# A change to a kernel

A Trainium2 kernel in Tile. Each change is traced through the code before it is run; then its result is given, and at the end why.

## The inputs

From the reference program:

~~~python
kernel_name = 'mk_sandwich_d1_jaxref_r4_06d1b7'
~~~

The reference program's inputs, by name, type and shape:

~~~text
L0_attn_x: float32 [8, 512, 256]
L0_attn_in_proj_w: float32 [1024, 256]
L0_attn_conv_w: float32 [512, 1, 4]
L0_attn_conv_b: float32 [512]
L0_attn_x_proj_w: float32 [33, 512]
L0_attn_dt_proj_w: float32 [512, 1]
L0_attn_dt_proj_b: float32 [512]
L0_attn_A_log: float32 [512, 16]
L0_attn_D: float32 [512]
L0_attn_out_proj_w: float32 [256, 512]
L0_ffn_Wq: float32 [16, 256, 64]
L0_ffn_Wk: float32 [16, 256, 64]
L0_ffn_Wv: float32 [16, 8, 256, 64]
L0_ffn_Wo: float32 [16, 8, 64, 256]
L0_ffn_Wsel_v: float32 [16, 8, 256]
L0_ffn_Wsel_o: float32 [16, 8, 256]
L0_ffn_ln1_g: float32 [256]
L0_ffn_ln1_b: float32 [256]
L0_ffn_ln2_g: float32 [256]
L0_ffn_ln2_b: float32 [256]
L0_ffn_W1: float32 [256, 1024]
L0_ffn_b1: float32 [1024]
L0_ffn_W2: float32 [1024, 256]
L0_ffn_b2: float32 [256]
~~~

## The kernel

This version passes the check below. Parts that the changes do not touch are left out, as marked.

~~~python
import heapq
import math
from contextlib import ExitStack
import concourse.bass as bass
import concourse.tile as tile
from concourse import mybir
from concourse._compat import with_exitstack
from concourse.masks import make_identity
F32 = mybir.dt.float32
AF = mybir.ActivationFunctionType
ALU = mybir.AluOpType
AX = mybir.AxisListType
PSUM = bass.MemoryType.PSUM
P = 128
B, S, D = 8, 512, 256
ND = D // P
NT = S // P
DI, NS, KC = 512, 16, 4
NC = DI // P
NG = 2
H, HP, E, F = 16, 64, 8, 1024
NF = F // P
NROT, BASE = 32, 10000.0
EPS = 1e-5
X0 = 6.5
S0 = 0.99849881774
FAR = 1e30
LEAST = 0.5
NET, FIRST = -9, 0.2
NS_PER_COL = {"tensor_tensor_scan": 2.2, "reciprocal": 6.4, "bn_stats": 1.5}
MANUAL = {mybir.EngineType.PE, mybir.EngineType.DVE, mybir.EngineType.Activation, mybir.EngineType.Pool}
CW, CB, DTB, DD, AL = 0, 4, 5, 6, 7
NCH = AL + NS
class _Norm:
    def __init__(self, nc, vector, const, pool):
        self.nc, self.vector, self.pool = nc, vector, pool
        self.power = const.tile([P, NT], F32, name="minus_half")
        nc.gpsimd.memset(self.power, -0.5)
    def __call__(self, out, rows):
        nc, vector, n = self.nc, self.vector, len(rows)
        st = self.pool.tile([P, n, 6], F32, tag="ln_st", name="ln_st")
        mv = self.pool.tile([P, n, 2], F32, tag="ln_mv", name="ln_mv")
        rs = self.pool.tile([P, n], F32, tag="ln_rs", name="ln_rs")
        for i, r in enumerate(rows):
            vector.bn_stats(st[:, i, :], r)
            vector.bn_aggr(mv[:, i, :], st[:, i, :])
            yield 0.0
        vector.tensor_scalar(rs, mv[:, :, 1], EPS, None, ALU.add)
        nc.gpsimd.tensor_tensor(rs, rs, self.power[:, :n], ALU.pow)
        yield 1.5
        for i, r in enumerate(rows):
            vector.tensor_scalar(
                out[:, i, :], r, mv[:, i, 0:1], rs[:, i : i + 1], ALU.subtract, ALU.mult
            )
            yield 0.1
class _Order:
    def __init__(self):
        self.now, self.n, self.queue, self.rest = 0.0, 0, [], []
        self.here, self.vec = 0.0, 0.0
    def pe(self, us):
        self.now += us
        self.here = self.now
    def vector(self, us):
        self.vec = max(self.vec, self.here) + us
    def after(self, us, do):
        heapq.heappush(self.queue, (self.here + us, self.n, do))
        self.n += 1
    def then(self, us, do):
        heapq.heappush(self.queue, (max(self.here, self.vec) + us, self.n, do))
        self.n += 1
    def start(self, parts, rank, us=0.0):
        self.rest.append([self.here + us, rank, parts])
    def _part(self, r, at):
        self.here, vec = at, self.vec
        wait = next(r[2], None)
        if wait is None:
            self.rest.remove(r)
        else:
            r[0] = max(self.here, self.vec if self.vec > vec else 0.0) + wait
    def run(self, until=None):
        while until is None or not until():
            due = self.queue[0][0] if self.queue else self.now + FAR
            most = min(due, self.now)
            ready = [r for r in self.rest if r[0] <= most]
            if ready and self.vec < most - LEAST + 1e-6:
                r = min(ready, key=lambda r: r[1])
                self._part(r, max(r[0], self.vec))
            elif due <= self.now:
                self.here = due
                heapq.heappop(self.queue)[2]()
            else:
                self.here = self.now
                if until is None:
                    return
                times = [max(r[0], self.vec + LEAST) for r in self.rest] + [due]
                self.now = self.here = min(times)
class _Vector:
    def __init__(self, engine, order):
        self.engine, self.order = engine, order
    def __getattr__(self, name):
        def traced(*args, **kw):
            cols = max(math.prod(a.shape[1:]) for a in args if hasattr(a, "shape"))
            self.order.vector(0.1 + NS_PER_COL.get(name, 1.13) * 1e-3 * cols)
            return getattr(self.engine, name)(*args, **kw)
        return traced
@with_exitstack
def kernel_body(
# ... lines 108 to 126 left out
):
    nc = tc.nc
    const = ctx.enter_context(tc.tile_pool(name="const", bufs=1))
    small = ctx.enter_context(tc.tile_pool(name="small", bufs=3))
    ident = const.tile([P, P], F32, name="ident")
    make_identity(nc, ident)
    order_of = _Order()
    vector = _Vector(nc.vector, order_of)
    norm = _Norm(nc, vector, const, small)
    args = (x, m_in, m_chan, m_x, m_dt, m_out, wqk, wv, wo, wsel, w1, b1, w2, rows, rope, turn)
    _layers(tc, ident, order_of, vector, norm, *args, out)
def _layers(
    tc, ident, order_of, vector, norm, x, m_in, m_chan, m_x, m_dt, m_out, wqk, wv, wo, wsel, w1,
    b1, w2, rows, rope, turn, out,
):
    nc = tc.nc
    with ExitStack() as ctx:
        pool = lambda name, bufs, **kw: ctx.enter_context(tc.tile_pool(name=name, bufs=bufs, **kw))
        const = pool("const1", 1)
        wpool = pool("weights", 2)
        seq = pool("seq", 2)
        big = pool("big", 7)
        half = pool("half", 5)
        work = pool("work", 2)
        one = pool("one", 1)
        step = pool("step", 2)
        small = pool("small1", 4)
        psum = pool("psum", 3, space=PSUM)
        psum_a = pool("psum_a", 1, space=PSUM)
        x1_d = [tc.dram_tile([P, NT, D], F32, name=f"x1_d_{b}") for b in range(B)]
        go_d = [tc.dram_tile([H * E, S], F32, name=f"go_d_{b}") for b in range(B)]
        bc_d = [tc.dram_tile([2 * NS + 1, S], F32, name=f"bc_d_{b}") for b in range(B)]
        sz_d = [tc.dram_tile([NC // 2, P, 2, S], F32, name=f"sz_d_{b}") for b in range(B)]
        wqk_d = [tc.dram_tile([P, 2, ND, P], F32, name=f"wqk_d_{i}") for i in range(H // 2)]
        chan = const.tile([P, NC, NCH], F32, name="chan")
        w_x = const.tile([P, NC, 2 * NS + 1], F32, name="w_x")
        w_dt = const.tile([P, NC], F32, name="w_dt")
        decay = const.tile([P, NC, NS], F32, name="decay")
        w_sel = const.tile([P, ND, 2 * H * E], F32, name="w_sel")
        angle = const.tile([P, 2, 1, S], F32, name="angle")
        sign = const.tile([P, 1], F32, name="sign")
        b1_t = const.tile([P, NF], F32, name="b1_t")
        rows_t = const.tile([P, 4, D], F32, name="rows_t")
        g1, o1, g2, o2 = (rows_t[:, i : i + 1, :].to_broadcast([P, NT, D]) for i in range(4))
        order = const.tile([P, E], F32, name="order")
        for e in range(E):
            nc.gpsimd.memset(order[:, e : e + 1], float(E - e))
        def first_constants():
            nc.sync.dma_start(out=chan, in_=m_chan)
            nc.sync.dma_start(out=w_x, in_=m_x)
            nc.sync.dma_start(out=w_dt, in_=m_dt.rearrange("o (m p) -> p (o m)", p=P))
            nc.scalar.activation(decay, chan[:, :, AL : AL + NS], AF.Exp)
            nc.scalar.mul(decay, decay, -1.0)
        def later_constants():
            nc.sync.dma_start(out=w_sel, in_=wsel)
            nc.sync.dma_start(out=angle[:, :, 0, :], in_=rope)
            half_turn = half.tile([P, P], F32, tag="half", name="half_turn")
            nc.sync.dma_start(out=half_turn, in_=turn)
            nc.sync.dma_start(out=b1_t, in_=b1)
            nc.sync.dma_start(
                out=rows_t.rearrange("p r d -> p (r d)"),
                in_=rows[:, : 4 * D].to_broadcast([P, 4 * D]),
            )
            yield 8.0
            vector.tensor_reduce(sign, half_turn, AX.X, ALU.add)
            vector.tensor_scalar(angle[:, 1, 0, :], angle[:, 1, 0, :], sign, None, ALU.mult)
            for i in range(H // 2):
                w = wpool.tile([P, 2, ND, P], F32, tag="wqk", name=f"wqk_s_{i}")
                nc.sync.dma_start(out=w, in_=wqk[i])
                yield 6.0
                nc.scalar.mul(w[:, 0], w[:, 0], HP**-0.5)
                nc.sync.dma_start(out=wqk_d[i], in_=w)
        def banks(name):
            return psum.tile([P, 2, S], F32, tag="mm", name=name)
        def to_features(to, frm, name):
            ps = banks(f"ps_tr_{name}")
            for c in range(ND):
                for t in range(NT):
                    nc.tensor.transpose(ps[:, c, bass.ts(t, P)], frm[:, t, bass.ts(c, P)], ident)
            nc.scalar.copy(to, ps)
        das = [const.tile([P, NG, S], F32, name=f"da_{i}") for i in range(2)]
        for da in das:
            nc.gpsimd.memset(da[:, :, 0:1], 0.0)
        n = NT * 2 * H
        state = {}
        pe, after, then = order_of.pe, order_of.after, order_of.then
        def front(b):
            while b > 1 and not (b - 2 in gated and (b < 3 or b - 3 in finished)):
                yield 1.0
            xin = big.tile([P, NT, D], F32, tag="big", name=f"xin_{b}")
            nc.sync.dma_start(out=xin, in_=x[b].rearrange("(t p) d -> p t d", p=P))
            xn = big.tile([P, NT, D], F32, tag="big", name=f"xn_m_{b}")
            yield 5.0
            yield from norm(xn, [xin[:, t, :] for t in range(NT)])
            xt = one.tile([P, ND, S], F32, tag="xt_m", name=f"xt_m_{b}")
            to_features(xt, xn, f"m_{b}")
            pe(1.05)
            yield 1.2
            def project(m):
                w = wpool.tile([P, ND, 2 * P], F32, tag="w_m", name=f"w_in_{b}_{m}")
                nc.sync.dma_start(out=w, in_=m_in[:, :, m * P : (m + 2) * P])
                ps = banks(f"ps_in_{b}_{m}")
                for i in range(2):
                    for c in range(ND):
                        nc.tensor.matmul(
                            ps[:, i, :], lhsT=w[:, c, bass.ts(i, P)], rhs=xt[:, c, :],
                            start=(c == 0), stop=(c == ND - 1),
                        )
                pe(3.42)
                return ps
            def gate():
                for m in range(0, NC, 2):
                    ps = project(NC + m)
                    sz = big.tile([P, 2, S], F32, tag="big", name=f"sz_{b}_{m}")
                    nc.scalar.activation(sz, ps, AF.Silu)
                    nc.sync.dma_start(out=sz_d[b][m // 2], in_=sz)
                    yield 1.5
            raw = []
            for m in range(0, NC, 2):
                ps = project(m)
                raw.append(big.tile([P, 2, S], F32, tag="big", name=f"raw_{b}_{m}"))
                nc.scalar.copy(raw[-1], ps)
                yield 1.2
            while b == 1 and 0 not in through:
                yield 1.0
            xs = []
            for m in range(NC):
                if m % 2 == 0:
                    xs.append(big.tile([P, 2, S], F32, tag="big", name=f"xs_{b}_{m}"))
                src, to = raw[m // 2][:, m % 2, :], xs[-1][:, m % 2, :]
                tap = lambda k: chan[:, m, CW + k : CW + k + 1]
                vector.tensor_scalar(
                    to, src, tap(KC - 1), chan[:, m, CB : CB + 1], ALU.mult, ALU.add
                )
                for k in range(KC - 1):
                    yield 0.0
                    late = KC - 1 - k
                    vector.scalar_tensor_tensor(
                        to[:, late:], src[:, : S - late], tap(k), to[:, late:], ALU.mult, ALU.add
                    )
                yield 0.0
            yield 0.1
            for xc in xs:
                nc.scalar.activation(xc, xc, AF.Silu)
            yield 3.6
            px = banks(f"ps_x_{b}")
            for m in range(NC):
                nc.tensor.matmul(
                    px[: 2 * NS + 1, 0, :], lhsT=w_x[:, m, :], rhs=xs[m // 2][:, m % 2, :],
                    start=(m == 0), stop=(m == NC - 1),
                )
            pe(3.42)
            bcd = half.tile([2 * NS + 1, S], F32, tag="half", name=f"bcd_{b}")
            nc.scalar.copy(bcd, px[: 2 * NS + 1, 0, :])
            nc.sync.dma_start(out=bc_d[b], in_=bcd)
            row = half.tile([P, S], F32, tag="half", name=f"row_{b}")
            nc.sync.dma_start(
                out=row, in_=bc_d[b][2 * NS : 2 * NS + 1, :].to_broadcast([P, S])
            )
            yield 1.0
            if b:
                yield from gate()
            yield 2.0
            us, lns = [], []
            for m in range(0, NC, 2):
                u = big.tile([P, 2, S], F32, tag="big", name=f"u_{b}_{m}")
                for i in range(2):
                    nc.scalar.activation(u[:, i, :], row, AF.Abs, **step_size(m + i))
                yield 1.4
                nc.scalar.activation(u, u, AF.Exp, scale=-1.0)
                us.append(u)
                yield 1.1
            for u in us:
                m = 2 * len(lns)
                ln = big.tile([P, 2, S], F32, tag="big", name=f"ln_{b}_{m}")
                lns.append(ln)
                nc.scalar.activation(ln, u, AF.Ln, bias=1.0)
                yield 2.4
                for i in range(2):
                    w = half.tile([P, S], F32, tag="half", name=f"w_{b}_{m + i}")
# ... lines 307 to 311 left out
                yield 0.0
            prepared[b] = xs, lns, row
            if b == 0:
                yield 9.0
                yield from gate()
        def step_size(m):
            return dict(scale=w_dt[:, m : m + 1], bias=chan[:, m, DTB : DTB + 1])
        def mamba(b):
            while b not in prepared or (b and b - 1 not in scanned):
                yield 0.5
            xs, lns, row = prepared[b]
            dt = one.tile([P, NC, S], F32, tag="dt", name=f"dt_{b}")
            dtx = one.tile([P, NC, S], F32, tag="dtx", name=f"dtx_{b}")
            for m in range(NC):
                nc.scalar.activation(dt[:, m, :], row, AF.Relu, **step_size(m))
                if m % 2:
                    yield 1.0
            for m in range(0, NC, 2):
                two = slice(m, m + 2)
                vector.tensor_tensor(dt[:, two], dt[:, two], lns[m // 2], ALU.add)
                yield 0.0
                vector.tensor_tensor(dtx[:, two], dt[:, two], xs[m // 2], ALU.mult)
                yield 0.1
            while b and b - 1 not in through:
                yield 0.5
            xc = one.tile([P, NC, S], F32, tag="xc", name=f"xc_{b}")
            for m in range(NC):
                nc.scalar.mul(xc[:, m, :], xs[m // 2][:, m % 2, :], chan[:, m, DD : DD + 1])
            def decays(k):
                g, m = k // NC * NG, k % NC
                for j in range(NG):
                    nc.scalar.activation(
                        das[k % 2][:, j, 1:S], dt[:, m, 1:S], AF.Exp,
                        scale=decay[:, m, g + j : g + j + 1],
                    )
            def add(k, h, j):
                nc.gpsimd.dma_start(out=xc[:, k % NC, :], in_=h[:, j, :], accum_op=ALU.add)
            scanning.add(b)
            if b + 1 < B:
                order_of.start(front(b + 1), 2 * b - 1 if b else FIRST)
                order_of.start(mamba(b + 1), 2 * (b + 1))
            steps = NS // NG * NC
            decays(0)
            hs = {}
            for k in range(steps):
                g, m = k // NC * NG, k % NC
                if m == 0:
                    bt = step.tile([P, NG, S], F32, tag="bt", name=f"bt_{b}_{g}")
                    ct = step.tile([P, NG, S], F32, tag="ct", name=f"ct_{b}_{g}")
                    for to, r in ((bt, g), (ct, NS + g)):
                        nc.sync.dma_start(
                            out=to.rearrange("p n s -> p (n s)"),
                            in_=bc_d[b][r : r + NG, :].rearrange("n s -> (n s)").unsqueeze(0)
                            .to_broadcast([P, NG * S]),
                        )
                h = hs[k] = step.tile([P, NG, S], F32, tag="h", bufs=4, name=f"h_{b}_{k}")
                vector.tensor_tensor(
                    h, bt, dtx[:, m : m + 1, :].to_broadcast([P, NG, S]), ALU.mult
                )
                if k + 1 < steps:
                    decays(k + 1)
                yield 0.0
                flat = h.rearrange("p n s -> p (n s)")
                vector.tensor_tensor_scan(
                    flat, das[k % 2].rearrange("p n s -> p (n s)"), flat, 0.0, ALU.mult, ALU.add
                )
                if k:
                    add(k - 1, hs[k - 1], 0)
                if k > 1:
                    add(k - 2, hs.pop(k - 2), 1)
                yield 0.0
                vector.tensor_tensor(h, h, ct, ALU.mult)
                yield 0.0
            add(steps - 1, hs[steps - 1], 0)
            add(steps - 2, hs[steps - 2], 1)
            scanned.add(b)
            while 0 < b < B - 1 and b + 1 not in prepared:
                yield 0.5
            sz = []
            for m in range(0, NC, 2):
                sz.append(big.tile([P, 2, S], F32, tag="big", name=f"sz_1_{b}_{m}"))
                nc.sync.dma_start(out=sz[-1], in_=sz_d[b][m // 2])
            xin = big.tile([P, NT, D], F32, tag="big", name=f"xin_1_{b}")
            nc.sync.dma_start(out=xin, in_=x[b].rearrange("(t p) d -> p t d", p=P))
            yield 5.2
            add(steps - 1, hs[steps - 1], 1)
            yield 3.5
            for m in range(0, NC, 2):
                vector.tensor_tensor(xc[:, m : m + 2], xc[:, m : m + 2], sz[m // 2], ALU.mult)
                yield 0.0
            yield 0.1
            w = []
            for m in range(0, NC, 2):
                w.append(wpool.tile([P, 2, D], F32, tag="w_m", name=f"w_out_{b}_{m}"))
                nc.sync.dma_start(out=w[-1], in_=m_out[:, m : m + 2, :])
            po = banks(f"ps_out_{b}").rearrange("p a (t d) -> p (a t) d", d=D)
            for t in range(NT):
                for m in range(NC):
                    nc.tensor.matmul(
                        po[:, t, :], lhsT=xc[:, m, bass.ts(t, P)], rhs=w[m // 2][:, m % 2, :],
                        start=(m == 0), stop=(m == NC - 1),
                    )
                pe(1.71)
                if t == 1:
                    yield 0.0
            through.add(b)
            x1 = big.tile([P, NT, D], F32, tag="big", name=f"x1_{b}")
            nc.scalar.copy(x1, po)
            yield 1.2
            yield from norm(x1, [x1[:, t, :] for t in range(NT)])
            vector.tensor_tensor(x1, x1, xin, ALU.add)
            nc.sync.dma_start(out=x1_d[b], in_=x1)
            yield 0.0
            while b > 1 and b - 2 not in summed:
                yield 1.0
            xn = big.tile([P, NT, D], F32, tag="big", name=f"xn_{b}")
            yield from norm(xn, [x1[:, t, :] for t in range(NT)])
            xt = seq.tile([P, ND, S], F32, tag="xt", name=f"xt_{b}")
            to_features(xt, xn, f"g_{b}")
            pe(1.05)
            yield 1.2
            key = big.tile([P, n, E], F32, tag="big", name=f"key_{b}")
            s = big.tile([P, n, E], F32, tag="big", name=f"s_{b}")
            ps = banks(f"ps_sel_{b}")
            for t in range(NT):
                for c in range(ND):
                    nc.tensor.matmul(
                        ps[:, t // 2, bass.ts(t % 2, 2 * H * E)], lhsT=xt[:, c, bass.ts(t, P)],
                        rhs=w_sel[:, c, :], start=(c == 0), stop=(c == ND - 1),
                    )
            pe(3.42)
            yield 0.1
            flat = ps.rearrange("p a (n e) -> p (a n) e", e=E)
            vector.tensor_scalar(key, flat, X0, None, ALU.min)
            nc.scalar.activation(s, flat, AF.Exp, scale=-1.0)
            yield 2.5
            vector.tensor_scalar(s, s, 1.0, None, ALU.add)
            yield 0.0
            gv = seq.tile([P, NT, H, E], F32, tag="gv", name=f"gv_{b}")
            gt = half.tile([P, NT, H, E], F32, tag="half", name=f"gt_{b}")
            which = "p (t g h) e -> p t g h e"
            def best(g, to):
                mine = lambda tile: tile.rearrange(which, t=NT, g=2)[:, :, g]
                sg, kg = mine(s), mine(key)
                for t in range(NT):
                    vector.reciprocal(sg[:, t], sg[:, t])
                    yield 0.0
                a = half.tile([P, NT, H, E], F32, tag="half", name=f"a_{b}_{g}")
                vector.tensor_scalar(a, sg, S0, 0.0, ALU.subtract, ALU.max)
                yield 0.0
                vector.scalar_tensor_tensor(kg, a, 16.0, kg, ALU.mult, ALU.add)
                yield 0.0
                for k in range(2):
                    hit = half.tile([P, NT, H, E], F32, tag="half", name=f"hit_{b}_{g}_{k}")
                    top = small.tile([P, NT, H], F32, tag="top", bufs=1, name=f"top_{b}_{g}_{k}")
# ... lines 467 to 492 left out
        def heads(b, best, gt):
# ... lines 494 to 501 left out
            go = half.tile([P, S], F32, tag="half", name=f"go_{b}")
# ... lines 503 to 505 left out
        class Pair:
            def __init__(self, b, pair):
                self.b, self.pair, self.id = b, pair, f"{b}_{pair}"
                self.xt, self.gv = state[b]
                self.p, self.og = {}, {}
                self.done = set()
            def need(self, *what):
                order_of.run(lambda: self.done.issuperset(what))
            def project(self):
                w = wpool.tile([P, 2, ND, P], F32, tag="wqk", name=f"wqk_{self.id}")
                nc.sync.dma_start(out=w, in_=wqk_d[self.pair])
                ps = banks(f"ps_qk_{self.id}")
                for i in range(2):
                    for c in range(ND):
                        nc.tensor.matmul(
                            ps[:, i, :], lhsT=w[:, i, c, :], rhs=self.xt[:, c, :],
                            start=(c == 0), stop=(c == ND - 1),
                        )
                pe(3.42)
                after(0.05, lambda: self.turned(ps))
            def turned(self, ps):
                self.sin = work.tile([P, 2, S], F32, tag="ve", name=f"sin_{self.id}")
                vector.tensor_tensor(
                    self.sin, ps, angle[:, 1].to_broadcast([P, 2, S]), ALU.mult
                )
                self.qk = one.tile([P, 2, S], F32, tag="qk", name=f"qk_{self.id}")
                vector.tensor_tensor(
                    self.qk, ps, angle[:, 0].to_broadcast([P, 2, S]), ALU.mult
                )
                then(0.0, self.rotate)
            def rotate(self):
                for j in range(0, P, HP):
                    for to, frm in ((j, j + NROT // 2), (j + NROT // 2, j)):
                        nc.gpsimd.dma_start(
                            out=self.qk[to : to + NROT // 2].rearrange("p i s -> p (i s)"),
                            in_=self.sin[frm : frm + NROT // 2].rearrange("p i s -> p (i s)"),
                            accum_op=ALU.add,
                        )
                self.done.add("qk")
            def scores(self, t):
                self.need("qk")
                if t == 0:
                    self.pt = one.tile([P, 2, NT, S], F32, tag="pt", name=f"pt_{self.id}")
# ... lines 549 to 556 left out
                low = small.tile([P, 2], F32, tag="low", name=f"low_{self.id}_{t}")
                p = self.p[t] = work.tile([P, 2, S], F32, tag="p", name=f"p_{self.id}_{t}")
                total = small.tile([P, 2], F32, tag="total", name=f"total_{self.id}_{t}")
                def lowest():
                    vector.tensor_reduce(low, ps, AX.X, ALU.max, negate=True)
                    then(0.0, exponentials)
                def exponentials():
                    for j in range(2):
                        nc.scalar.activation(
                            p[:, j, :], ps[:, j, :], AF.Exp, bias=low[:, j : j + 1],
                            accum_out=total[:, j : j + 1],
                        )
                    after(2.0, scaled)
                def scaled():
                    vector.reciprocal(total, total)
                    for j in range(2):
                        nc.scalar.mul(p[:, j, :], p[:, j, :], total[:, j : j + 1])
                    self.done.add(("p", t))
# ... lines 575 to 584 left out
                def copied():
                    nc.scalar.copy(
                        self.pt[:, :, :, bass.ts(t, P)], pp.rearrange("p j (i q) -> p j i q", q=P)
                    )
                    self.done.add(("pt", t))
                after(0.05, copied)
            def values(self, k):
                if k == 0:
                    self.v = one.tile([P, 2, NT, HP], F32, tag="v", name=f"v_{self.id}")
                j, t = k // 2, k % 2 * 2
                if t == 0:
                    self.wv = wpool.tile([P, ND, E * HP], F32, tag="wv", name=f"wv_{self.id}_{j}")
# ... lines 597 to 606 left out
            def weighted(self, k, ps):
                j, t = k // 2, k % 2 * 2
                ve = work.tile([P, 2, E, HP], F32, tag="ve", name=f"ve_{self.id}_{k}")
# ... lines 610 to 620 left out
            def attend(self):
# ... lines 622 to 630 left out
                self.o = one.tile([P, 1, S], F32, tag="o", name=f"o_{self.id}")
# ... lines 632 to 634 left out
            def weigh(self, q):
                gb = wpool.tile([P, 2, S], F32, tag="gb", name=f"gb_{self.id}_{q}")
                for j in range(2):
                    r = (2 * self.pair + j) * E + 2 * q
                    nc.sync.dma_start(
                        out=gb[j * HP : j * HP + HP].rearrange("p e s -> p (e s)"),
                        in_=go_d[self.b][r : r + 2, :].rearrange("e s -> (e s)")
                        .unsqueeze(0).to_broadcast([HP, 2 * S]),
                    )
                og = self.og[q] = work.tile([P, 2, S], F32, tag="og", name=f"og_{self.id}_{q}")
                vector.tensor_tensor(og, self.o.to_broadcast([P, 2, S]), gb, ALU.mult)
            def add_output(self, k):
                if self.pair == 0 and k == 0:
                    sums[self.b] = psum_a.tile([P, ND, S], F32, tag="sum", name=f"ps_a_{self.b}")
                pa, q, i = sums[self.b], k // 2, k % 2
                order_of.run(lambda: q in self.og)
                if i == 0:
                    w = self.wo = wpool.tile(
# ... lines 653 to 668 left out
        def feed_forward(b, pa):
            xt, _ = state.pop(b)
            acc = big.tile([P, ND, S], F32, tag="big", name=f"acc_{b}")
# ... lines 672 to 682 left out
            y = big.tile([P, NT, D], F32, tag="big", name=f"y_{b}")
# ... lines 684 to 690 left out
            yt = big.tile([P, ND, S], F32, tag="big", name=f"yt_{b}")
# ... lines 692 to 694 left out
            b2 = half.tile([P, 1, D], F32, tag="half", name=f"b2_{b}")
            nc.sync.dma_start(out=b2[:, 0, :], in_=rows[:, 4 * D :].to_broadcast([P, D]))
            vector.tensor_tensor(y, y, b2.to_broadcast([P, NT, D]), ALU.add)
            for k in range(2):
                w = big.tile([P, ND, F // 2], F32, tag="big", name=f"w1_{b}_{k}")
                nc.sync.dma_start(out=w, in_=w1[:, :, k * F // 2 : (k + 1) * F // 2])
                hid = []
                for f in range(0, NF // 2, 2):
                    ps = banks(f"ps_f1_{b}_{k}_{f}")
                    h = big.tile([P, 2, S], F32, tag="big", name=f"hid_{b}_{k}_{f}")
# ... lines 705 to 719 left out
                w = big.tile([P, NF // 2, D], F32, tag="big", name=f"w2_{b}_{k}")
                nc.sync.dma_start(out=w, in_=w2[:, k * NF // 2 : (k + 1) * NF // 2, :])
                ps = banks(f"ps_f2_{b}_{k}").rearrange("p a (t d) -> p (a t) d", d=D)
                for t in range(NT):
                    for f in range(NF // 2):
# ... lines 725 to 727 left out
                        )
                    pe(1.71)
                    if t == 1:
                        yield 0.0
# ... lines 732 to 734 left out
            z = big.tile([P, NT, D], F32, tag="big", name=f"z_{b}")
            x1 = big.tile([P, NT, D], F32, tag="big", name=f"x1_f_{b}")
            nc.sync.dma_start(out=x1, in_=x1_d[b])
            yield from norm(z, [y[:, t, :] for t in range(NT)])
            vector.tensor_tensor(z, z, g2, ALU.mult)
            yield 0.0
            vector.tensor_tensor(z, z, o2, ALU.add)
# ... lines 742 to 745 left out
            finished.add(b)
        sums, prepared = {}, {}
        scanning, scanned, through, gated, summed, finished = (set() for _ in range(6))
        def follow(b, pair):
            b, pair = (b, pair + 1) if pair + 1 < H // 2 else (b + 1, 0)
            if b < B:
                order_of.run(lambda: b in state)
                pairs[b, pair] = Pair(b, pair)
                pairs[b, pair].project()
        def ahead(n, following):
# ... lines 756 to 758 left out
            ):
                if isinstance(part, int):
                    if last:
                        last.add_output(part)
                elif isinstance(part, str):
                    {"v": n.values, "s": n.scores, "t": n.turn_over}[part[0]](int(part[1]))
                else:
                    part()
                order_of.run()
        last = None
        with tc.manual_schedule(engines=MANUAL):
            first = front(0)
            order_of.start(first, 0, next(first))
            order_of.start(mamba(0), 0)
            first_constants()
            order_of.run(lambda: 0 in scanning)
            order_of.start(later_constants(), NET)
            order_of.run(lambda: 0 in state)
            pairs = {}
            follow(-1, H // 2 - 1)
            for b in range(B):
                for pair in range(H // 2):
                    now = pairs.pop((b, pair))
                    ahead(now, lambda: follow(b, pair))
                    if pair == 0 and b:
                        order_of.start(feed_forward(b - 1, sums[b - 1]), NET)
                    order_of.run(lambda: b in gated)
                    now.attend()
                    order_of.run()
                    last = now
            for k in range(E):
                last.add_output(k)
                order_of.run()
            order_of.start(feed_forward(B - 1, sums[B - 1]), NET)
            order_of.run(lambda: not (order_of.queue or order_of.rest))
def _constants(np):
    half = NROT // 2
    inv = np.float32(BASE) ** (-np.arange(half, dtype=np.float32) / np.float32(half))
    ang = inv[:, None] * np.arange(S, dtype=np.float32)[None, :]
    cos, sin = np.ones((HP, S), np.float32), np.zeros((HP, S), np.float32)
    cos[:NROT] = np.tile(np.cos(ang), (2, 1))
    sin[:NROT] = np.tile(np.sin(ang), (2, 1))
    rope = np.stack([np.tile(cos, (2, 1)), np.tile(sin, (2, 1))], 1)
    turn = np.zeros((P, P), np.float32)
    for h in range(2):
        for i in range(half):
            a, b = h * HP + i, h * HP + half + i
            turn[b, a] = -1.0
            turn[a, b] = 1.0
    return rope, turn
def _laid_out(np, v):
    v = {k: np.asarray(a) for k, a in v.items()}
    m = {k[len("L0_attn_"):]: a for k, a in v.items() if k.startswith("L0_attn_")}
    f = {k[len("L0_ffn_"):]: a for k, a in v.items() if k.startswith("L0_ffn_")}
    def blocks(a):
        return np.moveaxis(a.reshape(-1, P, *a.shape[1:]), 0, 1)
    chan = np.concatenate(
        [m["conv_w"][:, 0, :]] + [m[k][:, None] for k in ("conv_b", "dt_proj_b", "D")] + [m["A_log"]], 1
    )
    x_rows = np.concatenate([m["x_proj_w"][1:], m["x_proj_w"][:1]], 0)
    qk = np.stack([f["Wq"], f["Wk"]], 0).reshape(2, H // 2, 2, ND, P, HP)
    qk = qk.transpose(1, 4, 0, 3, 2, 5).reshape(H // 2, P, 2, ND, P)
    wv = f["Wv"].reshape(H, E, ND, P, HP).transpose(0, 3, 2, 1, 4).reshape(H, P, ND, E * HP)
    wo = f["Wo"].reshape(H, E // 2, P, D).transpose(0, 2, 1, 3)
# ... lines 823 to 842 left out
def kernel(**inputs):
# ... lines 844 to 848 left out
    for name, a in _laid_out(np, inputs).items():
# ... lines 850 to 852 left out
        args.append(nc.dram_tensor(f"in_{name}_dram", a.shape, dt, kind="ExternalInput").ap())
    args.append(nc.dram_tensor("out_dram", (B, S, D), F32, kind="ExternalOutput").ap())
# ... lines 855 to 859 left out
~~~

## The check

Each version is built for the chip and then run in the instruction-level simulator with its race detector on. The run must end, and the outputs must be finite and agree with the reference within bounds. A version can fail by a data race, a semaphore race, a deadlock, NaN or inf, wrong values, a read of memory that it has not written, or a refusal by the build. The simulator fills memory that was never written with NaN and refuses most reads of bytes that still belong to an earlier tile. Tile gives a tile its slot at its first write; tiles of one tag take their slots in the order in which the code first writes them, while other ready work may be reordered; a deadlock over slots is found when the kernel is built.

## Change 1, to the kernel above

~~~diff
--- before.py
+++ after.py
@@ -26,6 +26,7 @@
 S0 = 0.99849881774
 FAR = 1e30
 LEAST = 0.5
+LEAST_FIRST = 0.1
 NET, FIRST = -9, 0.2
 NS_PER_COL = {"tensor_tensor_scan": 2.2, "reciprocal": 6.4, "bn_stats": 1.5}
 MANUAL = {mybir.EngineType.PE, mybir.EngineType.DVE, mybir.EngineType.Activation, mybir.EngineType.Pool}
@@ -57,6 +58,7 @@
     def __init__(self):
         self.now, self.n, self.queue, self.rest = 0.0, 0, [], []
         self.here, self.vec = 0.0, 0.0
+        self.least = LEAST_FIRST
     def pe(self, us):
         self.now += us
         self.here = self.now
@@ -82,7 +84,7 @@
             due = self.queue[0][0] if self.queue else self.now + FAR
             most = min(due, self.now)
             ready = [r for r in self.rest if r[0] <= most]
-            if ready and self.vec < most - LEAST + 1e-6:
+            if ready and self.vec < most - self.least + 1e-6:
                 r = min(ready, key=lambda r: r[1])
                 self._part(r, max(r[0], self.vec))
             elif due <= self.now:
@@ -92,7 +94,7 @@
                 self.here = self.now
                 if until is None:
                     return
-                times = [max(r[0], self.vec + LEAST) for r in self.rest] + [due]
+                times = [max(r[0], self.vec + self.least) for r in self.rest] + [due]
                 self.now = self.here = min(times)
 class _Vector:
     def __init__(self, engine, order):
@@ -162,6 +164,7 @@
         w_x = const.tile([P, NC, 2 * NS + 1], F32, name="w_x")
         w_dt = const.tile([P, NC], F32, name="w_dt")
         decay = const.tile([P, NC, NS], F32, name="decay")
+        b_t = const.tile([P, NT, NS], F32, name="b_t")
         w_sel = const.tile([P, ND, 2 * H * E], F32, name="w_sel")
         angle = const.tile([P, 2, 1, S], F32, name="angle")
         sign = const.tile([P, 1], F32, name="sign")
@@ -213,9 +216,13 @@
         def front(b):
             while b > 1 and not (b - 2 in gated and (b < 3 or b - 3 in finished)):
                 yield 1.0
-            xin = big.tile([P, NT, D], F32, tag="big", name=f"xin_{b}")
+            def tile_for(name, tag):
+                of, tag = (work, tag) if b == 1 else (big, "big")
+                return of.tile([P, 2, S], F32, tag=tag, name=name)
+            as_rows = lambda a: a.rearrange("p i s -> p (i s)").rearrange("p (t d) -> p t d", d=D)
+            xin = as_rows(tile_for(f"xin_{b}", "p"))
             nc.sync.dma_start(out=xin, in_=x[b].rearrange("(t p) d -> p t d", p=P))
-            xn = big.tile([P, NT, D], F32, tag="big", name=f"xn_m_{b}")
+            xn = as_rows(tile_for(f"xn_m_{b}", "p"))
             yield 5.0
             yield from norm(xn, [xin[:, t, :] for t in range(NT)])
             xt = one.tile([P, ND, S], F32, tag="xt_m", name=f"xt_m_{b}")
@@ -244,11 +251,9 @@
             raw = []
             for m in range(0, NC, 2):
                 ps = project(m)
-                raw.append(big.tile([P, 2, S], F32, tag="big", name=f"raw_{b}_{m}"))
+                raw.append(tile_for(f"raw_{b}_{m}", "ve"))
                 nc.scalar.copy(raw[-1], ps)
                 yield 1.2
-            while b == 1 and 0 not in through:
-                yield 1.0
             xs = []
             for m in range(NC):
                 if m % 2 == 0:
@@ -279,17 +284,26 @@
             bcd = half.tile([2 * NS + 1, S], F32, tag="half", name=f"bcd_{b}")
             nc.scalar.copy(bcd, px[: 2 * NS + 1, 0, :])
             nc.sync.dma_start(out=bc_d[b], in_=bcd)
+            if b == 0:
+                pb = banks("ps_b")
+                for t in range(NT):
+                    nc.tensor.transpose(
+                        pb[:, 0, bass.ts(t, NS)], bcd[:NS, bass.ts(t, P)], ident[:NS, :NS]
+                    )
+                nc.scalar.copy(b_t.rearrange("p t n -> p (t n)"), pb[:, 0, : NT * NS])
             row = half.tile([P, S], F32, tag="half", name=f"row_{b}")
             nc.sync.dma_start(
                 out=row, in_=bc_d[b][2 * NS : 2 * NS + 1, :].to_broadcast([P, S])
             )
             yield 1.0
+            while b == 1 and 0 not in scanning:
+                yield 1.0
             if b:
                 yield from gate()
             yield 2.0
             us, lns = [], []
             for m in range(0, NC, 2):
-                u = big.tile([P, 2, S], F32, tag="big", name=f"u_{b}_{m}")
+                u = tile_for(f"u_{b}_{m}", "og")
                 for i in range(2):
                     nc.scalar.activation(u[:, i, :], row, AF.Abs, **step_size(m + i))
                 yield 1.4
@@ -320,8 +334,46 @@
             while b not in prepared or (b and b - 1 not in scanned):
                 yield 0.5
             xs, lns, row = prepared[b]
+            steps = NS // NG * NC
             dt = one.tile([P, NC, S], F32, tag="dt", name=f"dt_{b}")
             dtx = one.tile([P, NC, S], F32, tag="dtx", name=f"dtx_{b}")
+            def decays(k):
+                g, m = k // NC * NG, k % NC
+                for j in range(NG):
+                    nc.scalar.activation(
+                        das[k % 2][:, j, 1:S], dt[:, m, 1:S], AF.Exp,
+                        scale=decay[:, m, g + j : g + j + 1],
+                    )
+            if b == 0:
+                turned = one.tile([P, 2, NT, S], F32, tag="pt", name="dtx_t")[:, 0]
+            ins = {}
+            def turn_inputs(m):
+                ps = banks(f"ps_dtx_{m}").rearrange("p i s -> p (i s)")
+                for t in range(NT):
+                    for i in range(2):
+                        nc.tensor.transpose(
+                            ps[:, bass.ts(2 * t + i, P)], dtx[:, m + i, bass.ts(t, P)], ident
+                        )
+                pe(1.05)
+                nc.scalar.copy(
+                    turned[:, :, m * P : (m + 2) * P], ps.rearrange("p (t c) -> p t c", c=2 * P)
+                )
+            def inputs(k):
+                g, m = k // NC * NG, k % NC
+                if m == 0:
+                    diag = step.tile([P, NT, NG, P], F32, tag="bt", name=f"diag_{g}")
+                    ins["diag"] = diag
+                    for t in range(NT):
+                        for j in range(NG):
+                            nc.scalar.mul(diag[:, t, j, :], ident, b_t[:, t, g + j : g + j + 1])
+                ps = ins[k] = banks(f"ps_u_{k}")
+                for t in range(NT):
+                    for j in range(NG):
+                        nc.tensor.matmul(
+                            ps[:, j, bass.ts(t, P)], lhsT=turned[:, t, bass.ts(m, P)],
+                            rhs=ins["diag"][:, t, j, :], start=True, stop=True,
+                        )
+                pe(1.75)
             for m in range(NC):
                 nc.scalar.activation(dt[:, m, :], row, AF.Relu, **step_size(m))
                 if m % 2:
@@ -332,58 +384,80 @@
                 yield 0.0
                 vector.tensor_tensor(dtx[:, two], dt[:, two], xs[m // 2], ALU.mult)
                 yield 0.1
+                if b == 0:
+                    turn_inputs(m)
             while b and b - 1 not in through:
                 yield 0.5
+            decays(0)
+            if b == 0:
+                inputs(0)
             xc = one.tile([P, NC, S], F32, tag="xc", name=f"xc_{b}")
             for m in range(NC):
                 nc.scalar.mul(xc[:, m, :], xs[m // 2][:, m % 2, :], chan[:, m, DD : DD + 1])
-            def decays(k):
-                g, m = k // NC * NG, k % NC
-                for j in range(NG):
-                    nc.scalar.activation(
-                        das[k % 2][:, j, 1:S], dt[:, m, 1:S], AF.Exp,
-                        scale=decay[:, m, g + j : g + j + 1],
-                    )
-            def add(k, h, j):
-                nc.gpsimd.dma_start(out=xc[:, k % NC, :], in_=h[:, j, :], accum_op=ALU.add)
+            def add(k, j):
+                if 0 <= k < by_dma:
+                    nc.gpsimd.dma_start(
+                        out=xc[:, k % NC, :], in_=hs[k][:, j, :], accum_op=ALU.add
+                    )
+            def add_last(k):
+                m, h = k % NC, hs[k]
+                if m % 2 == 0:
+                    last.append(
+                        banks("ps_y") if m else psum_a.tile([P, 2, S], F32, tag="sum", name="ps_y_0")
+                    )
+                terms = [h[:, j, :] for j in range(NG)] + [xc[:, m, :]]
+                for i, a in enumerate(terms):
+                    nc.tensor.matmul(
+                        last[-1][:, m % 2, :], lhsT=ident, rhs=a,
+                        start=(i == 0), stop=(i == len(terms) - 1),
+                    )
+                pe(2.6)
             scanning.add(b)
             if b + 1 < B:
-                order_of.start(front(b + 1), 2 * b - 1 if b else FIRST)
+                if b:
+                    order_of.start(front(b + 1), 2 * b - 1)
                 order_of.start(mamba(b + 1), 2 * (b + 1))
-            steps = NS // NG * NC
-            decays(0)
-            hs = {}
+            hs, last, by_dma = {}, [], steps if b else steps - NC
             for k in range(steps):
                 g, m = k // NC * NG, k % NC
                 if m == 0:
-                    bt = step.tile([P, NG, S], F32, tag="bt", name=f"bt_{b}_{g}")
                     ct = step.tile([P, NG, S], F32, tag="ct", name=f"ct_{b}_{g}")
-                    for to, r in ((bt, g), (ct, NS + g)):
+                    spread = [(ct, NS + g)]
+                    if b:
+                        bt = step.tile([P, NG, S], F32, tag="bt", name=f"bt_{b}_{g}")
+                        spread.insert(0, (bt, g))
+                    for to, r in spread:
                         nc.sync.dma_start(
                             out=to.rearrange("p n s -> p (n s)"),
                             in_=bc_d[b][r : r + NG, :].rearrange("n s -> (n s)").unsqueeze(0)
                             .to_broadcast([P, NG * S]),
                         )
                 h = hs[k] = step.tile([P, NG, S], F32, tag="h", bufs=4, name=f"h_{b}_{k}")
-                vector.tensor_tensor(
-                    h, bt, dtx[:, m : m + 1, :].to_broadcast([P, NG, S]), ALU.mult
-                )
+                u = h
+                if b:
+                    vector.tensor_tensor(
+                        h, bt, dtx[:, m : m + 1, :].to_broadcast([P, NG, S]), ALU.mult
+                    )
+                else:
+                    u = ins.pop(k)
                 if k + 1 < steps:
                     decays(k + 1)
+                    if b == 0:
+                        inputs(k + 1)
                 yield 0.0
-                flat = h.rearrange("p n s -> p (n s)")
+                flat = lambda a: a.rearrange("p n s -> p (n s)")
                 vector.tensor_tensor_scan(
-                    flat, das[k % 2].rearrange("p n s -> p (n s)"), flat, 0.0, ALU.mult, ALU.add
+                    flat(h), flat(das[k % 2]), flat(u), 0.0, ALU.mult, ALU.add
                 )
-                if k:
-                    add(k - 1, hs[k - 1], 0)
-                if k > 1:
-                    add(k - 2, hs.pop(k - 2), 1)
+                add(k - 1, 0)
+                add(k - 2, 1)
+                if k - 1 >= by_dma:
+                    add_last(k - 1)
                 yield 0.0
                 vector.tensor_tensor(h, h, ct, ALU.mult)
                 yield 0.0
-            add(steps - 1, hs[steps - 1], 0)
-            add(steps - 2, hs[steps - 2], 1)
+            add(steps - 1, 0)
+            add(steps - 2, 1)
             scanned.add(b)
             while 0 < b < B - 1 and b + 1 not in prepared:
                 yield 0.5
@@ -393,11 +467,16 @@
                 nc.sync.dma_start(out=sz[-1], in_=sz_d[b][m // 2])
             xin = big.tile([P, NT, D], F32, tag="big", name=f"xin_1_{b}")
             nc.sync.dma_start(out=xin, in_=x[b].rearrange("(t p) d -> p t d", p=P))
-            yield 5.2
-            add(steps - 1, hs[steps - 1], 1)
-            yield 3.5
+            if b:
+                yield 5.2
+                add(steps - 1, 1)
+                yield 3.5
+            else:
+                add_last(steps - 1)
+                yield 0.1
             for m in range(0, NC, 2):
-                vector.tensor_tensor(xc[:, m : m + 2], xc[:, m : m + 2], sz[m // 2], ALU.mult)
+                y = last[m // 2] if last else xc[:, m : m + 2]
+                vector.tensor_tensor(xc[:, m : m + 2], y, sz[m // 2], ALU.mult)
                 yield 0.0
             yield 0.1
             w = []
@@ -415,6 +494,8 @@
                 if t == 1:
                     yield 0.0
             through.add(b)
+            if b == 1:
+                order_of.least = LEAST
             x1 = big.tile([P, NT, D], F32, tag="big", name=f"x1_{b}")
             nc.scalar.copy(x1, po)
             yield 1.2
@@ -770,6 +851,7 @@
             first = front(0)
             order_of.start(first, 0, next(first))
             order_of.start(mamba(0), 0)
+            order_of.start(front(1), FIRST, 6.0)
             first_constants()
             order_of.run(lambda: 0 in scanning)
             order_of.start(later_constants(), NET)
~~~

### Trace

1. Hunks in order.
 - `LEAST_FIRST`, `self.least`: the tracing order's vector slack is 0.1 until `through` holds 1, then `LEAST`.
 - `b_t`: const `[P, NT, NS]`, 256 bytes per partition.
 - `front`: for b = 1, `tile_for` takes `xin`, `xn` from work tag "p", `raw` from "ve", `u` from "og". The wait on `through` goes; a wait on `scanning` comes after `row`. For b = 0, `pb` transposes B into `b_t`.
 - `mamba`: `decays` moves up. `turned` (tag "pt"), `turn_inputs`, `inputs` (tags "mm", "bt") and `add_last` (tags "sum", "mm") are new.
 - The scan's second operand is PSUM for b = 0. The last NC steps sum on PE.
 - `front(1)` now starts at 6.0 beside `front(0)`, with rank `FIRST`.

2. Do the new products give dtx times B? `turn_inputs(m)` writes block 2t+i at column (2t+i)·128, eight blocks in 1024 columns. The copy reads them as `p (t c)` with c = 256, so `turned[:, t, m*P + i*128 + c]` holds channel block m+i of sequence tile t. In `inputs(k)`, lhsT is [seq, channel] and rhs is `ident` with row p scaled by B. The output is [channel, seq] = dtx·B. `b_t` comes from `bcd[:NS]`, the rows that `bt` loaded at r = g. The product is right.

3. Accumulation flags. Each `inputs` matmul is a single group of 128 columns in bank j. The Trainium skill's PSUM page says `first_mm` clears bits and not data, so t = 0..2 survive t = 3. In `add_last`, m = 0 and m = 1 use separate 2 KiB banks of `ps_y_0`, three terms each. No group loses its sum.

4. Operands of the new vector instructions. The scan reads `das` in SBUF and `u` in PSUM; the last multiply reads `last[m // 2]` in PSUM and `sz` in SBUF. One PSUM tensor input per VectorE instruction is allowed.

5. Step counts: steps = 16/2·4 = 32 and by_dma = 28 for b = 0. At k = 0, `add(-1, 0)` and `add(-2, 1)` stop at `0 <= k`. At k = 28, `add(27, 0)` and `add(26, 1)` go; at k = 29, `add(27, 1)` goes and `add_last(28)` opens "sum". `add_last(31)` follows the loop. Every h is added once.

6. PSUM slots: tag "mm" has three tiles of two banks, "sum" one, eight banks in all. At step k, `ps_u_k` and `ps_u_{k+1}` are live, leaving one. At k = 31 only `ps_u_31` is live when `add_last(30)` takes `ps_y`. That fits.

7. Work tags: [P, 2, S] is 1024 floats, the size of "p", "ve" and "og" in the pairs. `xin_1`, `xn_m_1` and both `raw` are dead after the convolution; each tag has two slots for two tiles. These new homes hold no slot across a later requirement by themselves.

8. Does the early `front(1)` meet single-slot tags? It still does `xt = one.tile([P, ND, S], F32, tag="xt_m", ...)`, and `one = pool("one", 1)`. So `xt_m_1` needs `xt_m_0` released. Readers of `xt_m_0` are all `project(...)` calls of `front(0)`, including those in `gate()`: `ps = project(NC + m)` with `rhs=xt[:, c, :]`. For b = 0, `gate` still runs last: after `prepared[b] = xs, lns, row`, then `if b == 0: yield 9.0`, `yield from gate()`. The question is whether `front(1)` writes `xt_m_1` in code before that gate.

9. Timeline by hand.
 - `front(0)` has r[0] = 5.0. `mamba(0)` polls every 0.5 without vector work. `front(1)` starts at 6.0.
 - From 5.0, `front(0)` issues four bn pairs, each about 0.48 + 0.11 us, so vec reaches about 7.4; it then yields 1.5.
 - In that gap, or shortly after, `front(1)` passes its first loop (`b > 1` is false), issues its load and yields 5.0, becoming due at about 12 to 13.
 - `front(0)` normalises until about 11, then `to_features` and `pe(1.05)`, a yield of 1.2, `project(0)` with `pe(3.42)`, a yield of 1.2, `project(2)` with `pe(3.42)`, a yield of 1.2. Thus now is about 20 with vec still near 11.
 - During those yields `front(0)` is due later than now, while `front(1)` is ready with vec well below now - 0.1. It issues its four bn pairs, then after 1.5 its four normalisations, about 6 us in total.
 - Any remainder falls in the later gaps of `front(0)`: 3.6 after Silu, then 1.0, 2.0, 1.4, 1.1, 1.4, 1.1, 2.4, all before `prepared[0]`.

10. So `to_features(xt, xn, "m_1")` is traced before `prepared[0]`, while the gate of batch 0 comes at least 9.0 later. Could `front(1)` be held? The only waits ahead of `to_features` are the b > 1 loop, the 5.0 and the norm. The removed `through` wait stood after the projection anyway; the added `scanning` wait stands after `row`. Neither covers `xt_m`. What held it before was its start inside `mamba(0)`, followed by 5.0 us, while the gate of `front(0)` had rank 0 and the scans had rank 0, ahead of 0.2. That start is now gone for b = 0.

11. Follow the cycle. `nc.scalar.copy(to, ps)` is the first write of `xt_m_1`, so it needs the only slot. The slot frees after the gate's matmuls of batch 0. PE is in `MANUAL`, so its instructions keep code order. `front(1)`'s `project(0)` matmuls read `xt_m_1`, which the copy has not written. They are traced in turn before the gate too: after `to_features` only a 1.2 yield stands between, and the gate needs `prepared[0]` and 9.0. PE therefore stands at `project` of batch 1, behind it the gate of batch 0, which would free the slot. Activation also stands at the copy, and behind it are `front(0)`'s Silu, the copy of px, Exp and Ln, on which `mamba(0)` depends. The Trainium skill states ScalarE is strict FIFO and matmuls run in program order. Nothing breaks this cycle.

12. Remaining places, briefly. "big" with seven slots: at the second ln of batch 0, `xs_0` (2), `xs_1` (2), one dead u, one live u and one ln are held; lines 307 to 311 are left out, so whether u is read later there is not visible. `pt` for `turned` is released after `inputs(31)`, ahead of the pairs. `best`, `ahead` and `attend` are partly left out and do not bear on step 11.

13. Weighing: the arithmetic, banks and operands hold. The single slot of "xt_m" does not: the second tile's first write is traced ahead of the first tile's last readers on in-order engines. That cycle stands on any timing and would be found when the kernel is built, before any value is computed. The forecast is a deadlock.

Verdict before the run: it deadlocks (chance of passing: 6 in 100).

### Result

The version deadlocked.

~~~text
DeadlockException: Deadlock detected!
Tile wqk_s_2_517 (needed by I-518, InstDMACopy from kernel.py::198) is waiting for a slot of tag 'wqk' of pool 'weights' (bufs=2); all of that tag's slots are held by wqk_s_0_465, wqk_s_1_487.
Tile wv_0_1_0_1449 (needed by I-1450, InstDMACopy from kernel.py::678) is waiting for a slot of tag 'wv' of pool 'weights' (bufs=2); all of that tag's slots are held by wv_0_0_0_1229, wv_0_0_1_1310.
Tile xt_m_1_242 (needed by I-252, InstTensorCopy from kernel.py::209) is waiting for a slot of tag 'xt_m' of pool 'one' (bufs=1); all of that tag's slots are held by xt_m_0_196.
Tile w_in_0_4_429 (needed by I-430, InstDMACopy from kernel.py::234) is waiting for a slot of tag 'w_m' of pool 'weights' (bufs=2); all of that tag's slots are held by w_in_1_0_273, w_in_1_2_298.
Tile wo_0_0_2_1651 (needed by I-1652, InstDMACopy from kernel.py::737) is waiting for a slot of tag 'wo' of pool 'weights' (bufs=2); all of that tag's slots are held by wo_0_0_0_1480, wo_0_0_1_1533.
If the tiles on a line above must be live at the same time, raise bufs= for their tag or give some of them another tag.
  line 937, in kernel: with tile.TileContext(nc) as tc:
~~~

## Trying a fix

Step 11 found it: xt_m_1_242 (I-252, InstTensorCopy, line 209) waits on xt_m_0_196, which gate 0 still reads. The stalled projections hold w_in_1_0_273 and w_in_1_2_298, blocking w_in_0_4_429. xt_m_1 needs another home; seq's two-slot, same-size "xt" is then empty.

~~~diff
--- before.py
+++ after.py
@@ -226,5 +226,7 @@
             yield 5.0
             yield from norm(xn, [xin[:, t, :] for t in range(NT)])
-            xt = one.tile([P, ND, S], F32, tag="xt_m", name=f"xt_m_{b}")
+            xt = (seq if b == 1 else one).tile(
+                [P, ND, S], F32, tag="xt" if b == 1 else "xt_m", name=f"xt_m_{b}"
+            )
             to_features(xt, xn, f"m_{b}")
             pe(1.05)
~~~

xt_m_1 and xt_0 fill the two "xt" slots. xt_1 follows prepared[1], hence gate 1, the last reader of xt_m_1, so its slot is free; no space is added. PE can then pass batch 1's projections, and w_m drains. The risk is a hidden fault: "big" reaches exactly seven during front(0)'s Ln phase, resting on left-out lines, and "ve" and "og" must drain before the pairs use them. A pass is likelier than not. Chance of passing: 77 in 100.

The patched version passed the check.

The run confirms that moving `xt_m_1` to "xt" ends the deadlock, and that the feared shortages in "big", "ve" and "og" did not occur in the check; the patched version was not run on a chip. The "big" risk rested on left-out lines, as the forecast says. The patch cures the fault and keeps the early `front(1)`. It gives up no overlap that the code shows: `prepared[1]` already put `xt_1` after gate 1. A second "xt_m" slot would cost 4 KiB per partition, more than the pools leave free.

## Why change 1 failed

The rule is in the code and the message: `one` has `bufs=1`, and a slot is reused only after its readers. With PE in `MANUAL`, a PE reader of the old tile that is traced after PE's use of the new tile cannot run ahead of that use.

In the passing kernel `front(1)` started only inside `mamba(0)`, at `scanning.add(b)`; likely that later start and its rank kept it behind the gate, by tracing order alone.

On a chip. The build stops while the instructions are being ordered, so no program exists and nothing reaches a chip.

The trace in hindsight. The forecast was right, and steps 8, 10 and 11 decided it. One statement is false, in step 9: "now is about 20 with vec still near 11". With `front(1)` due near 12.5, within the 12 to 13 that the step gives, its bn work starts inside the 1.2 yield after `pe(1.05)`. By hand, vec has reached about 18 before the second projection of `front(0)` ends near 22. The order is unchanged, since `xt_m_1` still precedes the gate. The cycle in step 11 is sound but leaves out the "w_m" edge that the message prints. The "big" doubt of step 12 rests on left-out lines; no "big" line stands in the message, and the patched version passed with that tag untouched.

To carry over. When a generator is started earlier so that two batches overlap, list each tag that both write and that has fewer slots than the tiles then live. For each, check that no remaining use of the tile that holds the slot, nor anything which that use needs, stands on an in-order engine behind the write that waits for the slot or behind an instruction that needs the new tile.
